# Same-engine ordering between the two halves of the chunked LRU recurrence, in a raw-semaphore LRU + top-1 MoE kernel

A Trainium2 kernel in raw Bass, reviewed for correctness before it was run.

## The reference

~~~python
import numpy as np
import jax
import jax.numpy as jnp
def _softmax(x, axis=-1):
    return jax.nn.softmax(x, axis=axis)
def _gelu(x):
    return jax.nn.gelu(x, approximate=True)
def _silu(x):
    return jax.nn.silu(x)
def _sigmoid(x):
    return jax.nn.sigmoid(x)
def _layernorm(x, axis=-1, eps=1e-05):
    m = jnp.mean(x, axis=axis, keepdims=True)
    v = jnp.var(x, axis=axis, keepdims=True)
    return (x - m) / jnp.sqrt(v + eps)
def _scatter_add(tgt, idx, src, axis=0):
    return tgt.at[idx].add(src)
def _segment_sum(src, seg, n):
    return jax.ops.segment_sum(src, seg, n)
kernel_name = 'mk_recurrent_d1_jaxref_r8_36e326'
def setup_inputs(seed: int=0):
    np.random.seed(seed)
    _w = jnp.asarray
    def _L0_attn_setup():
        import jax, jax.numpy as jnp
        import numpy as np
        B, T, D_IN, D = (16, 256, 128, 128)
        LN_EPS = 1e-05
        def _lru_forward(x, W_in, b_in, params_log, W_mid, b_mid, w1_w, w1_b, w2_w, w2_b, ln_g, ln_b):
            u = jnp.einsum('btd,edh->ebth', x, W_in) + b_in[:, None, None, :]
            in_r, in_i, o = (u[0], u[1], u[2])
            p = jnp.exp(params_log)
            nu, theta, gamma = (p[0], p[1], p[2])
            lam = jnp.exp(jax.lax.complex(-nu, theta))
            uc = jax.lax.complex(gamma * in_r, gamma * in_i)
            f = jnp.broadcast_to(lam, uc.shape)
            def combine(a, b):
                fa, ua = a
                fb, ub = b
                return (fa * fb, fb * ua + ub)
            _, h = jax.lax.associative_scan(combine, (f, uc), axis=1)
            hidden = jnp.concatenate([h[:, -1, :].real, h[:, -1, :].imag], axis=-1)[None]
            hri = jnp.stack([h.real, h.imag])
            out2 = jnp.einsum('ebtd,edh->ebth', hri, W_mid) + b_mid[:, None, None, :]
            out = out2[0] - out2[1] + o
            y = jax.nn.gelu(out @ w1_w + w1_b, approximate=False)
            y = y @ w2_w + w2_b + out
            mean = jnp.mean(y, axis=-1, keepdims=True)
            var = jnp.var(y, axis=-1, keepdims=True)
            y = (y - mean) * jax.lax.rsqrt(var + LN_EPS) * ln_g + ln_b
            return (y, hidden)
        def _reference_tuple_inner(x, W_in, b_in, params_log, W_mid, b_mid, w1_w, w1_b, w2_w, w2_b, ln_g, ln_b):
            return _lru_forward(x, W_in, b_in, params_log, W_mid, b_mid, w1_w, w1_b, w2_w, w2_b, ln_g, ln_b)
        key = jax.random.key(seed)
        ks = jax.random.split(key, 13)
        s_in = 1.0 / np.sqrt(D_IN)
        s_d = 1.0 / np.sqrt(D)
        x = jax.random.normal(ks[0], (B, T, D_IN), jnp.float32)
        W_in = jax.random.uniform(ks[1], (3, D_IN, D), jnp.float32, -s_in, s_in)
        b_in = jax.random.uniform(ks[2], (3, D), jnp.float32, -s_in, s_in)
        r_min, r_max = (0.9, 0.999)
        u1 = jax.random.uniform(ks[3], (D,), jnp.float32)
        u2 = jax.random.uniform(ks[4], (D,), jnp.float32)
        nu_log = jnp.log(-0.5 * jnp.log(u1 * (r_max ** 2 - r_min ** 2) + r_min ** 2))
        theta_log = jnp.log(u2 * 2.0 * np.pi)
        lam_abs = jnp.exp(-jnp.exp(nu_log))
        gamma_log = jnp.log(jnp.sqrt(1.0 - lam_abs ** 2))
        params_log = jnp.stack([nu_log, theta_log, gamma_log])
        W_mid = jax.random.uniform(ks[5], (2, D, D), jnp.float32, -s_d, s_d)
        b_mid = jax.random.uniform(ks[6], (2, D), jnp.float32, -s_d, s_d)
        w1_w = jax.random.uniform(ks[7], (D, D), jnp.float32, -s_d, s_d)
        w1_b = jax.random.uniform(ks[8], (D,), jnp.float32, -s_d, s_d)
        w2_w = jax.random.uniform(ks[9], (D, D), jnp.float32, -s_d, s_d)
        w2_b = jax.random.uniform(ks[10], (D,), jnp.float32, -s_d, s_d)
        ln_g = jnp.ones((D,), jnp.float32)
        ln_b = jnp.zeros((D,), jnp.float32)
        return {'x': x, 'W_in': W_in, 'b_in': b_in, 'params_log': params_log, 'W_mid': W_mid, 'b_mid': b_mid, 'w1_w': w1_w, 'w1_b': w1_b, 'w2_w': w2_w, 'w2_b': w2_b, 'ln_g': ln_g, 'ln_b': ln_b}
    _L0_attn_in = _L0_attn_setup()
    def _L0_ffn_setup():
        import jax, jax.numpy as jnp
        import numpy as np
        D = 128
        H = 512
        E = 8
        B, N = (2, 256)
        key = jax.random.key(seed)
        ks = jax.random.split(key, 5)
        x = jax.random.normal(ks[0], (B, N, D), dtype=jnp.float32)
        W1 = jax.random.normal(ks[1], (E, D, H), dtype=jnp.float32) / np.sqrt(D)
        W2 = jax.random.normal(ks[2], (E, H, D), dtype=jnp.float32) / np.sqrt(H)
        Wg = jax.random.normal(ks[3], (D, E), dtype=jnp.float32) / np.sqrt(D)
        bg = jax.random.normal(ks[4], (E,), dtype=jnp.float32) * 0.01
        return {'x': x, 'W1': W1, 'W2': W2, 'Wg': Wg, 'bg': bg}
    _L0_ffn_in = _L0_ffn_setup()
    _d = {'L0_attn_x': _L0_attn_in['x'], 'L0_attn_W_in': _L0_attn_in['W_in'], 'L0_attn_b_in': _L0_attn_in['b_in'], 'L0_attn_params_log': _L0_attn_in['params_log'], 'L0_attn_W_mid': _L0_attn_in['W_mid'], 'L0_attn_b_mid': _L0_attn_in['b_mid'], 'L0_attn_w1_w': _L0_attn_in['w1_w'], 'L0_attn_w1_b': _L0_attn_in['w1_b'], 'L0_attn_w2_w': _L0_attn_in['w2_w'], 'L0_attn_w2_b': _L0_attn_in['w2_b'], 'L0_attn_ln_g': _L0_attn_in['ln_g'], 'L0_attn_ln_b': _L0_attn_in['ln_b'], 'L0_ffn_W1': _L0_ffn_in['W1'], 'L0_ffn_W2': _L0_ffn_in['W2'], 'L0_ffn_Wg': _L0_ffn_in['Wg'], 'L0_ffn_bg': _L0_ffn_in['bg']}
    _x0 = _d['L0_attn_x']
    _d['L0_attn_x'] = jax.random.normal(jax.random.fold_in(jax.random.key(seed), 1), (16, 256, 128), dtype=_x0.dtype)
    del _x0
    return _d
def reference(L0_attn_x, L0_attn_W_in, L0_attn_b_in, L0_attn_params_log, L0_attn_W_mid, L0_attn_b_mid, L0_attn_w1_w, L0_attn_w1_b, L0_attn_w2_w, L0_attn_w2_b, L0_attn_ln_g, L0_attn_ln_b, L0_ffn_W1, L0_ffn_W2, L0_ffn_Wg, L0_ffn_bg):
    def _L0_attn_ref(x, W_in, b_in, params_log, W_mid, b_mid, w1_w, w1_b, w2_w, w2_b, ln_g, ln_b):
        import jax, jax.numpy as jnp
        import numpy as np
        B, T, D_IN, D = (16, 256, 128, 128)
        LN_EPS = 1e-05
        def _lru_forward(x, W_in, b_in, params_log, W_mid, b_mid, w1_w, w1_b, w2_w, w2_b, ln_g, ln_b):
            u = jnp.einsum('btd,edh->ebth', x, W_in) + b_in[:, None, None, :]
            in_r, in_i, o = (u[0], u[1], u[2])
            p = jnp.exp(params_log)
            nu, theta, gamma = (p[0], p[1], p[2])
            lam = jnp.exp(jax.lax.complex(-nu, theta))
            uc = jax.lax.complex(gamma * in_r, gamma * in_i)
            f = jnp.broadcast_to(lam, uc.shape)
            def combine(a, b):
                fa, ua = a
                fb, ub = b
                return (fa * fb, fb * ua + ub)
            _, h = jax.lax.associative_scan(combine, (f, uc), axis=1)
            hidden = jnp.concatenate([h[:, -1, :].real, h[:, -1, :].imag], axis=-1)[None]
            hri = jnp.stack([h.real, h.imag])
            out2 = jnp.einsum('ebtd,edh->ebth', hri, W_mid) + b_mid[:, None, None, :]
            out = out2[0] - out2[1] + o
            y = jax.nn.gelu(out @ w1_w + w1_b, approximate=False)
            y = y @ w2_w + w2_b + out
            mean = jnp.mean(y, axis=-1, keepdims=True)
            var = jnp.var(y, axis=-1, keepdims=True)
            y = (y - mean) * jax.lax.rsqrt(var + LN_EPS) * ln_g + ln_b
            return (y, hidden)
        def _reference_tuple_inner(x, W_in, b_in, params_log, W_mid, b_mid, w1_w, w1_b, w2_w, w2_b, ln_g, ln_b):
            return _lru_forward(x, W_in, b_in, params_log, W_mid, b_mid, w1_w, w1_b, w2_w, w2_b, ln_g, ln_b)
        return _reference_tuple_inner(x, W_in, b_in, params_log, W_mid, b_mid, w1_w, w1_b, w2_w, w2_b, ln_g, ln_b)[0]
    def _L0_ffn_ref(x, W1, W2, Wg, bg):
        import jax, jax.numpy as jnp
        import numpy as np
        D = 128
        H = 512
        E = 8
        B, N = (2, 256)
        b, n, d = x.shape
        e = Wg.shape[1]
        xf = x.reshape(b * n, d)
        logits = xf @ Wg + bg
        one_hot = jax.nn.one_hot(jnp.argmax(logits, axis=-1), e, dtype=x.dtype)
        h = jax.nn.gelu(jnp.einsum('td,edh->eth', xf, W1), approximate=True)
        y = jnp.einsum('eth,ehd->etd', h, W2)
        out = jnp.einsum('etd,te->td', y, one_hot)
        return out.reshape(b, n, d)
    x = L0_attn_x
    xn = _layernorm(x, axis=-1)
    s = _L0_attn_ref(xn, L0_attn_W_in, L0_attn_b_in, L0_attn_params_log, L0_attn_W_mid, L0_attn_b_mid, L0_attn_w1_w, L0_attn_w1_b, L0_attn_w2_w, L0_attn_w2_b, L0_attn_ln_g, L0_attn_ln_b)
    g = _silu(_L0_ffn_ref(xn, L0_ffn_W1, L0_ffn_W2, L0_ffn_Wg, L0_ffn_bg))
    x = x + s * g
    return x
_drawn_inputs = setup_inputs
def setup_inputs(seed=0):
    import zlib
    import numpy as np
    out = dict(_drawn_inputs(seed))
    spreads = {'L0_attn_ln_g': (1.0, 0.2), 'L0_attn_ln_b': (0.0, 0.1)}
    factors = {'L0_attn_w1_b': 6.279}
    for name, (base, spread) in spreads.items():
        noise = np.random.default_rng([zlib.crc32(name.encode()), seed]).standard_normal(out[name].shape)
        drawn = base * np.exp(spread * noise) if base else spread * noise
        out[name] = jnp.asarray(drawn.astype(out[name].dtype))
    for name, factor in factors.items():
        out[name] = (out[name] * factor).astype(out[name].dtype)
    return out
~~~

## The kernel before

This version failed with a data race:

~~~text
RaceCondition: Single-core race (core 0)
WRITE(ra) without proper synchronization with prior op READ(ra) which is DVE instruction #264, but this WRITE is only synchronized with DVE instructions through #263.
Prior Instruction I-1078 : DVE TensorTensor wait:S[dve_step]>=179 out=[dt.float32@carry_set+1:[[2048, 128], [64, 8], [1, 63]]] in=[dt.float32@ra_set:[[512, 128], [64, 8], [1, 63]], dt.float32@rb_set:[[512, 128], [64, 8], [1, 63]]] op=AluOpType.subtract 
Current Instruction I-1085 : DVE TensorScalarPtr wait:S[vin_done]>=2 out=[dt.float32@ra_set:[[512, 128], [1, 512]]] in=[dt.float32@bank6_set:[[512, 128], [1, 512]], dt.float32@vbias_set:[[2, 128], [1, 1]], dt.float32@cosk_set:[[64, 128], [0, 8], [1, 64]]] op0=AluOpType.add reverse0=False op1=AluOpType.mult reverse1=False apply_transpose=False is_tensor_scalar_addr=False is_scalar_tensor_tensor=True is_tensor_tensor_scan=False negate_second_output=False  update:S[dve_step]++1
~~~

~~~python
from contextlib import ExitStack
import concourse.bass as bass
from concourse import mybir
P = 128
F32 = mybir.dt.float32
BF16 = mybir.dt.bfloat16
I32 = mybir.dt.int32
ALU = mybir.AluOpType
ACT = mybir.ActivationFunctionType
AX_X = mybir.AxisListType.X
CH = 4
EPS = 1e-5
TWO_PI_HI = 6.28125
TWO_PI_LO = 6.283185307179586 - TWO_PI_HI
def lru_moe(nc, x, W_small, columns, rows, W1, W2, Wg, bg, out):
    B, T, D = x.shape
    _, E, H = W1.shape
    NB = B * T // (P * CH)
    NT = NB * CH
    K = T // CH
    HALF = NB // 2
    BPH = B // 2
    HC = H // P
    NTILE = NT + E - 1
    NTOK = B * T
    RW = D + 4
    RING = 4
    NBLK = 2 * CH
    HEAD = 6
    ROUNDS = (NTILE - 1 - HEAD) // RING
    assert D == P and K * 2 == P and H == 512 and E == 8
    xs_dram = nc.dram_tensor("sorted_rows", (NTILE * P, RW), F32, kind="Internal").ap()
    gate_dram = nc.dram_tensor("gate_rows", (NTOK + RING * P, D), F32, kind="Internal").ap()
    ctx = ExitStack()
    with ctx:
        def sb(name, shape, dt=F32):
            return ctx.enter_context(nc.sbuf_tensor(name, shape, dt))
        def sem(name):
            return ctx.enter_context(nc.semaphore(name))
        bank = [ctx.enter_context(nc.psum_tensor(f"bank{i}", [P, 512], F32)) for i in range(8)]
        x_sb = sb("x_sb", [P, NB, CH, D])
        xn = sb("xn", [P, NT, RW])
        xnT = sb("xnT", [P, CH, NB * P])
        w_small = sb("w_small", [P, 7, D])
        wi, wm, w1s, w2s = w_small[:, 0:3, :], w_small[:, 3:5, :], w_small[:, 5, :], w_small[:, 6, :]
        wg = sb("wg", [P, E])
        up_w = sb("up_w", [P, E * H])
        down_w = sb("down_w", [P, E * HC * D])
        cols_sb = sb("cols_sb", [P, 10])
        plog, bin_c, bmid_c = cols_sb[:, 0:3], cols_sb[:, 3:6], cols_sb[:, 6:8]
        w1b_c, w2b_c = cols_sb[:, 8:9], cols_sb[:, 9:10]
        g_row = sb("g_row", [P, D])
        b_row = sb("b_row", [P, D])
        bg_row = sb("bg_row", [P, E])
        ident = sb("ident", [P, P])
        tri = sb("tri", [P, P], BF16)
        ones_b = sb("ones_b", [P, P], BF16)
        ones_f = sb("ones_f", [P, E * (NT + 1)])
        neg_half = sb("neg_half", [P, NT])
        e_minus = sb("e_minus", [P, E])
        tile_at = sb("tile_at", [P, NTILE])
        fill = sb("fill", [P, RING, RW])
        pexp = sb("pexp", [P, 3])
        mag = sb("mag", [P, 2])
        ang = sb("ang", [P, 8])
        angi = sb("angi", [P, 1], I32)
        cs = sb("cs", [P, 2])
        lam = sb("lam", [P, CH + 1, 2])
        glam = sb("glam", [P, CH + 1, 3])
        phas = sb("phas", [P, 16, 2])
        tmp1 = sb("tmp1", [P, 16])
        vbias = sb("vbias", [P, 2])
        cosk = sb("cosk", [P, K])
        sink = sb("sink", [P, K])
        decay = sb("decay", [P, 512])
        wT = sb("wT", [P, 2, D])
        tv = sb("tv", [P, CH - 1, 2, D])
        v_w = sb("v_w", [P, CH, 2, D])
        b_w = sb("b_w", [P, CH + 1, D])
        c_w = sb("c_w", [P, CH + 1, D])
        m_w = sb("m_w", [P, CH, D])
        wtmp = sb("wtmp", [P, 2, 5 * D])
        bm = sb("bm", [P, 1])
        obias = sb("obias", [P, CH])
        st = sb("st", [P, NT, 6])
        mv = sb("mv", [P, NT, 2])
        veps = sb("veps", [P, NT])
        rstd = sb("rstd", [P, NT])
        lg = sb("lg", [P, NT, E])
        cand = sb("cand", [P, NT, E])
        top = sb("top", [P, NT])
        pick = sb("pick", [P, NT])
        onehot = sb("onehot", [P, E, NT], BF16)
        totals = sb("totals", [P, E, NT])
        cnt = sb("cnt", [P, E])
        cnti = sb("cnti", [P, E], I32)
        aug = sb("aug", [P, E, NT + 1])
        base = sb("base", [P, E, NT + 1])
        posm = sb("posm", [P, E, NT])
        slot_f = sb("slot_f", [P, NT])
        slot = sb("slot", [P, NT], I32)
        tcmp = sb("tcmp", [P, NTILE, E - 1])
        tex_f = sb("tex_f", [P, NTILE])
        tex = sb("tex", [P, NTILE], I32)
        ra = sb("ra", [P, 512])
        rb = sb("rb", [P, 512])
        rc = sb("rc", [P, 512])
        rd = sb("rd", [P, 512])
        gs = sb("gs", [P, 2, 512])
        carry = sb("carry", [P, 2, NB * P])
        outT = sb("outT", [P, 4, 512])
        g1 = sb("g1", [P, 2, 512])
        yT = sb("yT", [P, 2, 512])
        fst = sb("fst", [P, NT, 6])
        fmv = sb("fmv", [P, NT, 2])
        fveps = sb("fveps", [P, NT])
        frstd = sb("frstd", [P, NT])
        s_sb = sb("s_sb", [P, NB, CH, D])
        xs_in = sb("xs_in", [P, RING, RW])
        xsT = sb("xsT", [P, 2, P])
        hid = sb("hid", [P, 2, H])
        hidT = sb("hidT", [P, 2, H])
        th = sb("th", [P, 2, D])
        gate = sb("gate", [P, RING, D])
        token = sb("token", [P, NTILE], I32)
        gate_in = sb("gate_in", [P, NB, CH, D])
        x_in = [sem(f"x_in{i}") for i in range(NB)]
        par_in = sem("par_in")
        win_in = sem("win_in")
        wmid_in = sem("wmid_in")
        row_in = sem("row_in")
        up_in = sem("up_in")
        down_in = sem("down_in")
        const_ready = sem("const_ready")
        pool_step = sem("pool_step")
        dve_step = sem("dve_step")
        act_step = sem("act_step")
        fill_ready = sem("fill_ready")
        filled = sem("filled")
        exp_ready = sem("exp_ready")
        ang_ready = sem("ang_ready")
        cs_ready = sem("cs_ready")
        wT_done = sem("wT_done")
        wT_ready = sem("wT_ready")
        tv_ready = sem("tv_ready")
        vT_done = sem("vT_done")
        v_ready = sem("v_ready")
        bc_ready = sem("bc_ready")
        m_done = sem("m_done")
        m_ready = sem("m_ready")
        stat_ready = sem("stat_ready")
        rstd_ready = sem("rstd_ready")
        xn_ready = sem("xn_ready")
        xT_done = sem("xT_done")
        xT_ready = sem("xT_ready")
        logits_done = sem("logits_done")
        onehot_ready = sem("onehot_ready")
        count_done = sem("count_done")
        slot_ready = sem("slot_ready")
        tex_ready = sem("tex_ready")
        vin_done = sem("vin_done")
        rot_read = sem("rot_read")
        carry_ready = sem("carry_ready")
        o_done = sem("o_done")
        outT_ready = sem("outT_ready")
        w1_done = sem("w1_done")
        g1_ready = sem("g1_ready")
        w2_done = sem("w2_done")
        y_ready = sem("y_ready")
        yT_done = sem("yT_done")
        fstat_ready = sem("fstat_ready")
        frstd_ready = sem("frstd_ready")
        z_ready = sem("z_ready")
        s_ready = sem("s_ready")
        sorted_out = sem("sorted_out")
        xs_ld = [sem(f"xs_ld{i}") for i in range(RING)]
        xsT_done = sem("xsT_done")
        xsT_ready = sem("xsT_ready")
        up_done = sem("up_done")
        hid_ready = sem("hid_ready")
        hidT_done = sem("hidT_done")
        hidT_ready = sem("hidT_ready")
        down_done = sem("down_done")
        th_ready = sem("th_ready")
        gate_ready = sem("gate_ready")
        gate_out = [sem(f"gate_out{i}") for i in range(RING)]
        gate_ld = [sem(f"gate_ld{i}") for i in range(NB)]
        prod_ready = sem("prod_ready")
        sum_ready = sem("sum_ready")
        stored = sem("stored")
        ps_wT = bank[4]
        ps_vT = [bank[5], bank[6]]
        ps_x = [bank[0], bank[1]]
        ps_lg = bank[2]
        ps_rt = bank[3]
        ps_v = [[bank[4], bank[5]], [bank[6], bank[7]]]
        ps_m, ps_mb = bank[0], bank[1]
        ps_o = [bank[0], bank[1]]
        ps_1 = [bank[2], bank[3]]
        ps_2 = [bank[6], bank[7]]
        ps_y = [bank[4], bank[5]]
        ps_xs = bank[0]
        ps_up = [bank[1], bank[2]]
        ps_hT = [bank[3], bank[4]]
        ps_dn = [bank[5], bank[6]]
        x_dram = x.rearrange("b t d -> (b t) d").rearrange("(g p j) d -> g p j d", p=P, j=CH)
        out_dram = out.rearrange("b t d -> (b t) d").rearrange("(g p j) d -> g p j d", p=P, j=CH)
        gate_v = gate_dram[0:NTOK, :].rearrange("(g p j) d -> g p j d", p=P, j=CH)
        def tok(bb, j):
            return xnT[:, j, bb * P:(bb + 1) * P]
        def bk(ap):
            return ap.rearrange("p (b k) -> p b k", k=K)
        def over_b(tab, n=K):
            return tab.unsqueeze(1).broadcast_to([P, BPH, n])
        block = ctx.enter_context(nc.Block())
        @block.sync
        def _(sp):
            for bb in range(NB):
                sp.dma_start(x_sb[:, bb, :, :], x_dram[bb]).then_inc(x_in[bb], 16)
            sp.wait_ge(fill_ready, 1)
            rounds = NTILE // RING
            whole = rounds * RING * P
            for u in range(RING):
                sp.dma_start(xs_dram[0:whole, :].rearrange("(i u p) c -> u p i c", u=RING, p=P)[u],
                             fill[:, u, :].unsqueeze(1).broadcast_to([P, rounds, RW])).then_inc(filled, 16)
            sp.dma_start(xs_dram[whole:NTILE * P, :].rearrange("(u p) c -> p u c", p=P),
                         fill[:, 0:NTILE - rounds * RING, :]).then_inc(filled, 16)
            sp.dma_start(up_w[:, :], W1.rearrange("d e h -> d (e h)")).then_inc(up_in, 16)
            sp.dma_start(down_w[:, :], W2.rearrange("p e c d -> p (e c d)")).then_inc(down_in, 16)
            sp.wait_ge(sorted_out, 16 * NT)
            def load(t, r):
                sp.dma_start(xs_in[:, r, :], xs_dram[bass.ds(t * P, P), :]).then_inc(xs_ld[r], 16)
            for t in range(RING):
                load(t, t)
            rounds = NTILE // RING - 1
            with sp.Fori(0, rounds) as i:
                for u in range(RING):
                    sp.wait_ge(xsT_ready, i * RING + u + 1)
                    load(i * RING + u + RING, u)
            for t in range((rounds + 1) * RING, NTILE):
                sp.wait_ge(xsT_ready, t - RING + 1)
                load(t, t % RING)
            for r in range(RING):
                sp.wait_ge(gate_out[r], 16 * ((NTILE - r + RING - 1) // RING))
            for bb in range(NB):
                sp.dma_start(gate_in[:, bb, :, :], gate_v[bb]).then_inc(gate_ld[bb], 16)
            for bb in range(NB):
                sp.wait_ge(sum_ready, bb + 1)
                sp.dma_start(out_dram[bb], x_sb[:, bb, :, :]).then_inc(stored, 16)
            sp.wait_ge(stored, 16 * NB)
        @block.gpsimd
        def _(pool):
            count = [0]
            def link(ins):
                count[0] += 1
                ins.then_inc(pool_step, 1)
                pool.wait_ge(pool_step, count[0])
            nc.gpsimd.memset(neg_half[:], -0.5)
            nc.gpsimd.memset(tri[:], 1.0)
            nc.gpsimd.memset(ones_b[:], 1.0)
            nc.gpsimd.memset(ones_f[:], 1.0)
            nc.gpsimd.memset(fill[:], 0.0)
            nc.gpsimd.memset(carry[:], 0.0)
            link(nc.gpsimd.memset(ident[:], 0.0))
            nc.gpsimd.affine_select(out=ident[:], in_=ident[:], compare_op=ALU.not_equal, fill=1.0,
                                    base=0, pattern=[[1, P]], channel_multiplier=-1)
            nc.gpsimd.affine_select(out=tri[:], in_=tri[:], compare_op=ALU.is_gt, fill=0.0,
                                    base=0, pattern=[[1, P]], channel_multiplier=-1)
            nc.gpsimd.iota(e_minus[:], pattern=[[1, E]], base=-E, channel_multiplier=0,
                           allow_small_or_imprecise_dtypes=True)
            nc.gpsimd.iota(tile_at[:], pattern=[[P, NTILE]], base=0, channel_multiplier=0,
                           allow_small_or_imprecise_dtypes=True)
            nc.gpsimd.iota(xn[:, :, D:RW].bitcast(I32), pattern=[[P * CH, NB], [1, CH], [0, RW - D]],
                           base=0, channel_multiplier=CH).then_inc(const_ready, 1)
            nc.gpsimd.iota(fill[:, :, D:RW].bitcast(I32), pattern=[[P, RING], [0, RW - D]],
                           base=NTOK, channel_multiplier=1).then_inc(fill_ready, 1)
            for bb in range(NB):
                n = slice(bb * CH, (bb + 1) * CH)
                pool.wait_ge(stat_ready, bb + 1)
                link(nc.gpsimd.tensor_scalar(veps[:, n], mv[:, n, 1], EPS, None, ALU.add))
                nc.gpsimd.tensor_tensor(rstd[:, n], veps[:, n], neg_half[:, n], ALU.pow).then_inc(rstd_ready, 1)
            pool.wait_ge(filled, 16 * (RING + 1))
            pool.wait_ge(slot_ready, 1)
            for n in range(NT):
                nc.gpsimd.indirect_dma_start(out=xs_dram, out_offset=bass.IndirectOffsetOnAxis(ap=slot[:, n:n + 1], axis=0),
                                             in_=xn[:, n, :], in_offset=None).then_inc(sorted_out, 16)
            def affine(b):
                hf, j = divmod(b, CH)
                z = s_sb[:, hf * HALF:(hf + 1) * HALF, j, :]
                pool.wait_ge(z_ready, b + 1)
                link(nc.gpsimd.tensor_tensor(z, z, g_row[:].unsqueeze(1).broadcast_to([P, HALF, D]), ALU.mult))
                nc.gpsimd.tensor_tensor(z, z, b_row[:].unsqueeze(1).broadcast_to([P, HALF, D]),
                                        ALU.add).then_inc(s_ready, 1)
            pool.wait_ge(row_in, 16 * 3)
            link(nc.gpsimd.tensor_scalar(g_row[:], g_row[:], 0.5, None, ALU.mult))
            link(nc.gpsimd.tensor_scalar(b_row[:], b_row[:], 0.5, None, ALU.mult))
            for b in range(NBLK):
                pool.wait_ge(fstat_ready, b + 1)
                n = slice(b * HALF, (b + 1) * HALF)
                link(nc.gpsimd.tensor_scalar(fveps[:, n], fmv[:, n, 1], EPS, None, ALU.add))
                nc.gpsimd.tensor_tensor(frstd[:, n], fveps[:, n], neg_half[:, n], ALU.pow).then_inc(frstd_ready, 1)
                if b >= 1:
                    affine(b - 1)
            affine(NBLK - 1)
            for t in range(NTILE):
                pool.wait_ge(gate_ready, t + 1)
                nc.gpsimd.indirect_dma_start(out=gate_dram, out_offset=bass.IndirectOffsetOnAxis(ap=token[:, t:t + 1], axis=0),
                                             in_=gate[:, t % RING, :], in_offset=None).then_inc(gate_out[t % RING], 16)
            for bb in range(NB):
                pool.wait_ge(prod_ready, bb + 1)
                nc.gpsimd.tensor_tensor(x_sb[:, bb, :, :], x_sb[:, bb, :, :], gate_in[:, bb, :, :],
                                        ALU.add).then_inc(sum_ready, 1)
        @block.scalar
        def _(act):
            act.dma_start(cols_sb[:, :], columns).then_inc(par_in, 16)
            act.dma_start(w_small[:, 0:3, :], W_small[:, 0:3, :]).then_inc(win_in, 16)
            act.dma_start(wg[:, :], Wg).then_inc(win_in, 16)
            act.dma_start(w_small[:, 3:7, :], W_small[:, 3:7, :]).then_inc(wmid_in, 16)
            act.dma_start(bg_row[:, :], bg.rearrange("(a d) -> a d", a=1).broadcast_to([P, E])).then_inc(row_in, 16)
            act.dma_start(g_row[:, :], rows[0:1, :].broadcast_to([P, D])).then_inc(row_in, 16)
            act.dma_start(b_row[:, :], rows[1:2, :].broadcast_to([P, D])).then_inc(row_in, 16)
            act.wait_ge(par_in, 16)
            nc.scalar.activation(pexp[:], plog, ACT.Exp).then_inc(act_step, 1)
            act.wait_ge(act_step, 1)
            nc.scalar.activation(mag[:, 0:1], pexp[:, 0:1], ACT.Exp, scale=-1.0)
            nc.scalar.activation(mag[:, 1:2], pexp[:, 0:1], ACT.Exp, scale=-float(CH)).then_inc(exp_ready, 1)
            act.wait_ge(ang_ready, 1)
            nc.scalar.activation(cs[:], ang[:, 4:6], ACT.Sin).then_inc(cs_ready, 1)
            act.wait_ge(wT_done, 1)
            nc.scalar.copy(wT[:, :, :], ps_wT[:, 0:2 * D]).then_inc(wT_ready, 1)
            def evac_x(bb):
                act.wait_ge(xT_done, bb + 1)
                nc.scalar.copy(xnT[:, :, bb * P:(bb + 1) * P],
                               ps_x[bb % 2][:, :].rearrange("p (j c) -> p j c", j=CH)).then_inc(xT_ready, 1)
            for bb in range(NB):
                evac_x(bb)
            act.wait_ge(vT_done, 1)
            nc.scalar.copy(v_w[:, 1:3, :, :], ps_vT[0][:, :])
            nc.scalar.copy(v_w[:, 3, :, :], ps_vT[1][:, 0:2 * D]).then_inc(v_ready, 1)
            for b in range(NBLK + 1):
                if b < NBLK:
                    act.wait_ge(o_done, b + 1)
                    if b >= 4:
                        act.wait_ge(y_ready, b - 3)
                    nc.scalar.activation(outT[:, b % 4, :], ps_o[b % 2][:, :], ACT.Identity,
                                         bias=obias[:, b % CH:b % CH + 1]).then_inc(outT_ready, 1)
                if b >= 1:
                    k = b - 1
                    act.wait_ge(w1_done, k + 1)
                    if k >= 2:
                        act.wait_ge(w2_done, k - 1)
                    nc.scalar.activation(g1[:, k % 2, :], ps_1[k % 2][:, :], ACT.Gelu,
                                         bias=w1b_c[:, 0:1]).then_inc(g1_ready, 1)
            def hidden(t, s):
                r2 = s % 2
                act.wait_ge(up_done, t + 1)
                if s >= 2:
                    act.wait_ge(hidT_done, t - 1)
                nc.scalar.activation(hid[:, r2, :], ps_up[r2][:, :], ACT.Gelu_apprx_tanh).then_inc(hid_ready, 1)
            def tanh(t, s):
                r2 = s % 2
                act.wait_ge(down_done, t + 1)
                nc.scalar.activation(th[:, r2, :], ps_dn[r2][:, 0:D], ACT.Tanh, scale=0.5).then_inc(th_ready, 1)
            def step(t, s):
                if s < NTILE:
                    hidden(t, s)
                if s >= 2:
                    tanh(t - 2, s - 2)
            for t in range(HEAD):
                step(t, t)
            with act.Fori(0, ROUNDS) as i:
                for u in range(RING):
                    step(i * RING + HEAD + u, HEAD + u)
            for t in range(HEAD + ROUNDS * RING, NTILE + 2):
                step(t, t)
        @block.vector
        def _(dve):
            count = [0]
            def mark(ins):
                count[0] += 1
                ins.then_inc(dve_step, 1)
            def settle():
                dve.wait_ge(dve_step, count[0])
            def link(ins):
                mark(ins)
                settle()
            V = nc.vector
            pl, ql = lambda l: lam[:, l, 0:1], lambda l: lam[:, l, 1:2]
            def cmul(dst, a, b):
                mark(V.tensor_tensor(tmp1[:, 0:2], a, b, ALU.mult))
                mark(V.tensor_tensor(tmp1[:, 2:3], a[:, 0:1], b[:, 1:2], ALU.mult))
                link(V.tensor_tensor(tmp1[:, 3:4], a[:, 1:2], b[:, 0:1], ALU.mult))
                mark(V.tensor_tensor(dst[:, 0:1], tmp1[:, 0:1], tmp1[:, 1:2], ALU.subtract))
                link(V.tensor_tensor(dst[:, 1:2], tmp1[:, 2:3], tmp1[:, 3:4], ALU.add))
            dve.wait_ge(exp_ready, 1)
            link(V.tensor_scalar(ang[:, 0:1], pexp[:, 1:2], 1.0 / 6.283185307179586, None, ALU.mult))
            link(V.tensor_copy(angi[:], ang[:, 0:1]))
            link(V.tensor_copy(ang[:, 1:2], angi[:]))
            link(V.scalar_tensor_tensor(out=ang[:, 2:3], in0=ang[:, 1:2], scalar=-TWO_PI_HI, in1=pexp[:, 1:2],
                                        op0=ALU.mult, op1=ALU.add))
            link(V.scalar_tensor_tensor(out=ang[:, 3:4], in0=ang[:, 1:2], scalar=-TWO_PI_LO, in1=ang[:, 2:3],
                                        op0=ALU.mult, op1=ALU.add))
            link(V.tensor_scalar(ang[:, 4:5], ang[:, 3:4], 3.1415925, -3.1415925, ALU.min, ALU.max))
            link(V.tensor_scalar(ang[:, 6:7], ang[:, 4:5], -1.0, None, ALU.mult))
            link(V.tensor_tensor(ang[:, 7:8], ang[:, 4:5], ang[:, 6:7], ALU.max))
            V.tensor_scalar(ang[:, 5:6], ang[:, 7:8], -1.0, 1.5707963267948966,
                            ALU.mult, ALU.add).then_inc(ang_ready, 1)
            def stats(bb):
                dve.wait_ge(x_in[bb], 16)
                for j in range(CH):
                    mark(V.bn_stats(st[:, bb * CH + j, :], x_sb[:, bb, j, :]))
                settle()
                for j in range(CH):
                    last = V.bn_aggr(mv[:, bb * CH + j, :], st[:, bb * CH + j, :])
                last.then_inc(stat_ready, 1)
            def normalise(bb):
                dve.wait_ge(rstd_ready, bb + 1)
                for j in range(CH):
                    n = bb * CH + j
                    last = V.tensor_scalar(xn[:, n, 0:D], x_sb[:, bb, j, :], mv[:, n, 0:1], rstd[:, n:n + 1],
                                           ALU.subtract, ALU.mult)
                last.then_inc(xn_ready, 1)
            stats(0)
            for bb in range(1, NB):
                stats(bb)
                normalise(bb - 1)
            normalise(NB - 1)
            dve.wait_ge(cs_ready, 1)
            mark(V.memset(lam[:, 0, 0:1], 1.0))
            mark(V.memset(lam[:, 0, 1:2], 0.0))
            mark(V.tensor_scalar(pl(1), cs[:, 1:2], mag[:, 0:1], None, ALU.mult))
            mark(V.tensor_scalar(ql(1), cs[:, 0:1], mag[:, 0:1], None, ALU.mult))
            mark(V.tensor_copy(phas[:, 8, 0:1], cs[:, 1:2]))
            link(V.tensor_copy(phas[:, 8, 1:2], cs[:, 0:1]))
            for l in range(1, CH):
                cmul(lam[:, l + 1, :], lam[:, l, :], lam[:, 1, :])
            dve.wait_ge(wT_ready, 1)
            for l in range(1, CH):
                mark(V.tensor_scalar(wtmp[:, 0, l * D:(l + 1) * D], wT[:, 1, :], ql(l), None, ALU.mult))
                link(V.tensor_scalar(wtmp[:, 1, l * D:(l + 1) * D], wT[:, 1, :], pl(l), None, ALU.mult))
                V.scalar_tensor_tensor(out=tv[:, l - 1, 0, :], in0=wT[:, 0, :], scalar=pl(l),
                                       in1=wtmp[:, 0, l * D:(l + 1) * D], op0=ALU.mult, op1=ALU.subtract)
                last = V.scalar_tensor_tensor(out=tv[:, l - 1, 1, :], in0=wT[:, 0, :], scalar=ql(l),
                                              in1=wtmp[:, 1, l * D:(l + 1) * D], op0=ALU.mult, op1=ALU.add)
            last.then_inc(tv_ready, 1)
            dve.wait_ge(logits_done, 1)
            dve.wait_ge(row_in, 16 * 3)
            dve.wait_ge(const_ready, 1)
            link(V.tensor_tensor(lg[:], ps_lg[:, 0:NT * E].rearrange("p (n e) -> p n e", e=E),
                                 bg_row[:].unsqueeze(1).broadcast_to([P, NT, E]), ALU.add))
            link(V.tensor_reduce(top[:], lg[:], AX_X, ALU.max))
            link(V.tensor_tensor(cand[:], lg[:], top[:].unsqueeze(2).broadcast_to([P, NT, E]), ALU.is_equal))
            link(V.tensor_tensor(cand[:], cand[:], e_minus[:].unsqueeze(1).broadcast_to([P, NT, E]), ALU.mult))
            link(V.tensor_reduce(pick[:], cand[:], AX_X, ALU.min))
            V.tensor_tensor(onehot[:], pick[:].unsqueeze(1).broadcast_to([P, E, NT]),
                            e_minus[:].unsqueeze(2).broadcast_to([P, E, NT]), ALU.is_equal).then_inc(onehot_ready, 1)
            dve.wait_ge(count_done, 1)
            before = ps_rt[:, 0:E * NT].rearrange("p (e n) -> p e n", e=E)
            mark(V.tensor_copy(aug[:, :, 1:NT + 1], ps_rt[:, E * NT:2 * E * NT].rearrange("p (e n) -> p e n", e=E)))
            settle()
            link(V.tensor_reduce(cnt[:], aug[:, :, 1:NT + 1], AX_X, ALU.add))
            link(V.tensor_scalar(cnti[:], cnt[:], float(P - 1), None, ALU.add))
            link(V.tensor_scalar(cnti[:], cnti[:], 7, 7, ALU.logical_shift_right, ALU.logical_shift_left))
            mark(V.memset(aug[:, 0, 0:1], 0.0))
            link(V.tensor_tensor(aug[:, 1:E, 0], cnti[:, 0:E - 1], cnt[:, 0:E - 1], ALU.subtract))
            link(V.tensor_tensor_scan(base[:].rearrange("p e n -> p (e n)"), ones_f[:],
                                      aug[:].rearrange("p e n -> p (e n)"), 0.0, ALU.mult, ALU.add))
            link(V.tensor_tensor(posm[:], before, base[:, :, 0:NT], ALU.add))
            link(V.tensor_tensor(posm[:], posm[:], onehot[:], ALU.mult))
            link(V.tensor_reduce(slot_f[:], posm[:].rearrange("p e n -> p n e"), AX_X, ALU.add))
            V.tensor_copy(slot[:], slot_f[:]).then_inc(slot_ready, 1)
            link(V.tensor_tensor(tcmp[:], tile_at[:].unsqueeze(2).broadcast_to([P, NTILE, E - 1]),
                                 base[:, 1:E, 0].unsqueeze(1).broadcast_to([P, NTILE, E - 1]), ALU.is_ge))
            link(V.tensor_reduce(tex_f[:], tcmp[:], AX_X, ALU.add))
            V.tensor_scalar(tex[:], tex_f[:], float(H), None, ALU.mult).then_inc(tex_ready, 1)
            link(V.tensor_reduce(tmp1[:, 4:6], lam[:, 0:CH, :].rearrange("p l c -> p c l"), AX_X, ALU.add))
            cmul(vbias[:, 0:2], bin_c[:, 0:2], tmp1[:, 4:6])
            cmul(phas[:, 9, :], phas[:, 8, :], phas[:, 8, :])
            cmul(phas[:, 0, :], phas[:, 9, :], phas[:, 9, :])
            mark(V.memset(cosk[:, 0:1], 1.0))
            link(V.memset(sink[:, 0:1], 0.0))
            n, s = 1, 0
            while n < K:
                c_n, s_n = phas[:, s, 0:1], phas[:, s, 1:2]
                mark(V.tensor_scalar(ra[:, 0:n], sink[:, 0:n], s_n, None, ALU.mult))
                link(V.tensor_scalar(rb[:, 0:n], sink[:, 0:n], c_n, None, ALU.mult))
                mark(V.scalar_tensor_tensor(out=sink[:, n:2 * n], in0=cosk[:, 0:n], scalar=s_n, in1=rb[:, 0:n],
                                            op0=ALU.mult, op1=ALU.add))
                link(V.scalar_tensor_tensor(out=cosk[:, n:2 * n], in0=cosk[:, 0:n], scalar=c_n, in1=ra[:, 0:n],
                                            op0=ALU.mult, op1=ALU.subtract))
                if 2 * n < K:
                    cmul(phas[:, s + 1, :], phas[:, s, :], phas[:, s, :])
                n, s = 2 * n, s + 1
            link(V.tensor_scalar(decay[:], ones_f[:, 0:1].broadcast_to([P, 512]), mag[:, 1:2], None, ALU.mult))
            link(V.memset(bk(decay[:])[:, :, 0:1], 0.0))
            dve.wait_ge(wmid_in, 16)
            mark(V.tensor_scalar(glam[:, :, 0:2], lam[:, :, :], pexp[:, 2:3], None, ALU.mult))
            settle()
            link(V.tensor_scalar(glam[:, :, 2:3], glam[:, :, 1:2], -1.0, None, ALU.mult))
            for l in range(CH + 1):
                mark(V.tensor_scalar(wtmp[:, 0, l * D:(l + 1) * D], wm[:, 1, :], glam[:, l, 1:2], None, ALU.mult))
                mark(V.tensor_scalar(wtmp[:, 1, l * D:(l + 1) * D], wm[:, 1, :], glam[:, l, 0:1], None, ALU.mult))
            settle()
            for l in range(CH + 1):
                V.scalar_tensor_tensor(out=b_w[:, l, :], in0=wm[:, 0, :], scalar=glam[:, l, 0:1],
                                       in1=wtmp[:, 0, l * D:(l + 1) * D], op0=ALU.mult, op1=ALU.subtract)
                last = V.scalar_tensor_tensor(out=c_w[:, l, :], in0=wm[:, 0, :], scalar=glam[:, l, 2:3],
                                              in1=wtmp[:, 1, l * D:(l + 1) * D], op0=ALU.mult, op1=ALU.subtract)
            last.then_inc(bc_ready, 1)
            link(V.tensor_tensor(bm[:], bmid_c[:, 0:1], bmid_c[:, 1:2], ALU.subtract))
            link(V.tensor_tensor(bm[:], bm[:], bin_c[:, 2:3], ALU.add))
            def recurrence(hf):
                vr, vi = ps_v[hf][0], ps_v[hf][1]
                br, bi = vbias[:, 0:1], vbias[:, 1:2]
                dve.wait_ge(vin_done, hf + 1)
                for dst, src, b, tab in ((ra, vr, br, cosk), (rb, vi, bi, sink), (rc, vi, bi, cosk), (rd, vr, br, sink)):
                    mark(V.scalar_tensor_tensor(out=bk(dst[:]), in0=bk(src[:]), scalar=b, in1=over_b(tab[:]),
                                                op0=ALU.add, op1=ALU.mult))
                settle()
                mark(V.tensor_tensor(ra[:], ra[:], rb[:], ALU.add))
                mark(V.tensor_tensor(rc[:], rc[:], rd[:], ALU.subtract))
                settle()
                mark(V.tensor_tensor_scan(gs[:, 0, :], decay[:], ra[:], 0.0, ALU.mult, ALU.add))
                link(V.tensor_tensor_scan(gs[:, 1, :], decay[:], rc[:], 0.0, ALU.mult, ALU.add))
                for dst, c, tab in ((ra, 0, cosk), (rb, 1, sink), (rc, 0, sink), (rd, 1, cosk)):
                    mark(V.tensor_tensor(bk(dst[:]), bk(gs[:, c, :]), over_b(tab[:]), ALU.mult))
                settle()
                cols = slice(hf * 512, (hf + 1) * 512)
                V.tensor_tensor(bk(carry[:, 0, cols])[:, :, 1:K], bk(ra[:])[:, :, 0:K - 1],
                                bk(rb[:])[:, :, 0:K - 1], ALU.subtract)
                last = V.tensor_tensor(bk(carry[:, 1, cols])[:, :, 1:K], bk(rc[:])[:, :, 0:K - 1],
                                       bk(rd[:])[:, :, 0:K - 1], ALU.add)
                last.then_inc(carry_ready, 1)
            recurrence(0)
            dve.wait_ge(m_done, 1)
            V.tensor_tensor(m_w[:, 0, :], ps_m[:, 0:D], wi[:, 2, :], ALU.add)
            V.tensor_copy(m_w[:, 1:CH, :], ps_m[:, D:CH * D])
            V.tensor_tensor_scan(obias[:], ones_f[:, 0:CH], ps_mb[:, 0:CH], bm[:, 0:1],
                                 ALU.mult, ALU.add).then_inc(m_ready, 1)
            recurrence(1)
            for b in range(2, NBLK + 4):
                k = b - 2
                if k < NBLK:
                    dve.wait_ge(w2_done, k + 1)
                    if k >= 2:
                        dve.wait_ge(yT_done, k - 1)
                    V.scalar_tensor_tensor(out=yT[:, k % 2, :], in0=ps_2[k % 2][:, :], scalar=w2b_c[:, 0:1],
                                           in1=outT[:, k % 4, :], op0=ALU.add, op1=ALU.add).then_inc(y_ready, 1)
                k = b - 4
                if k >= 0:
                    hf, j = divmod(k, CH)
                    dve.wait_ge(frstd_ready, k + 1)
                    for q in range(HALF):
                        n = k * HALF + q
                        last = V.tensor_scalar(s_sb[:, hf * HALF + q, j, :], ps_y[k % 2][:, q * P:(q + 1) * P],
                                               fmv[:, n, 0:1], frstd[:, n:n + 1], ALU.subtract, ALU.mult)
                    last.then_inc(z_ready, 1)
                k = b - 3
                if 0 <= k < NBLK:
                    dve.wait_ge(yT_done, k + 1)
                    for q in range(HALF):
                        mark(V.bn_stats(fst[:, k * HALF + q, :], ps_y[k % 2][:, q * P:(q + 1) * P]))
                    settle()
                    for q in range(HALF):
                        last = V.bn_aggr(fmv[:, k * HALF + q, :], fst[:, k * HALF + q, :])
                    last.then_inc(fstat_ready, 1)
            def evac_x(t, s):
                dve.wait_ge(xsT_done, t + 1)
                V.tensor_copy(token[:, bass.ds(t, 1)], xs_in[:, s % RING, D:D + 1].bitcast(I32))
                V.tensor_copy(xsT[:, s % 2, :], ps_xs[:, (s % RING) * P:(s % RING + 1) * P]).then_inc(xsT_ready, 1)
            def evac_h(t, s):
                r2 = s % 2
                dve.wait_ge(hidT_done, t + 1)
                V.tensor_copy(hidT[:, r2, :], ps_hT[r2][:, :]).then_inc(hidT_ready, 1)
            def silu2(t, s, rnd):
                dve.wait_ge(th_ready, t + 1)
                if s >= RING:
                    dve.wait_ge(gate_out[s % RING], rnd * 16)
                V.scalar_tensor_tensor(out=gate[:, s % RING, :], in0=th[:, s % 2, :], scalar=1.0,
                                       in1=ps_dn[s % 2][:, 0:D], op0=ALU.add, op1=ALU.mult).then_inc(gate_ready, 1)
            def step(t, s, rnd):
                if s + 1 < NTILE:
                    evac_x(t + 1, s + 1)
                if 0 <= s - 1 < NTILE:
                    evac_h(t - 1, s - 1)
                if s >= 2:
                    silu2(t - 2, s - 2, rnd)
            evac_x(0, 0)
            for t in range(HEAD):
                step(t, t, (t - 2) // RING)
            with dve.Fori(0, ROUNDS) as i:
                for u in range(RING):
                    step(i * RING + HEAD + u, HEAD + u, i + (HEAD + u - 2) // RING)
            for t in range(HEAD + ROUNDS * RING, NTILE + 2):
                step(t, t, (t - 2) // RING)
            for bb in range(NB):
                dve.wait_ge(gate_ld[bb], 16)
                dve.wait_ge(s_ready, NBLK)
                V.tensor_tensor(gate_in[:, bb, :, :], gate_in[:, bb, :, :], s_sb[:, bb, :, :],
                                ALU.mult).then_inc(prod_ready, 1)
        @block.tensor
        def _(pe):
            mm, tr = nc.tensor.matmul, nc.tensor.transpose
            pe.wait_ge(const_ready, 1)
            pe.wait_ge(win_in, 16 * 2)
            tr(ps_wT[:, 0:D], wi[:, 0, :], ident[:])
            tr(ps_wT[:, D:2 * D], wi[:, 1, :], ident[:]).then_inc(wT_done, 1)
            def logits(bb):
                pe.wait_ge(xT_ready, bb + 1)
                for j in range(CH):
                    n = bb * CH + j
                    last = mm(ps_lg[:, n * E:(n + 1) * E], tok(bb, j), wg[:], start=True, stop=True)
                return last
            for bb in range(NB):
                pe.wait_ge(xn_ready, bb + 1)
                for j in range(CH):
                    last = tr(ps_x[bb % 2][:, j * P:(j + 1) * P], xn[:, bb * CH + j, 0:D], ident[:])
                last.then_inc(xT_done, 1)
                if bb >= 1:
                    logits(bb - 1)
            logits(NB - 1).then_inc(logits_done, 1)
            pe.wait_ge(tv_ready, 1)
            for i in range(2 * (CH - 1)):
                l, c = divmod(i, 2)
                last = tr(ps_vT[i // 4][:, (i % 4) * D:(i % 4 + 1) * D], tv[:, l, c, :], ident[:])
            last.then_inc(vT_done, 1)
            pe.wait_ge(onehot_ready, 1)
            hot = onehot[:].rearrange("p e n -> p (e n)")
            mm(ps_rt[:, 0:E * NT], tri[:], hot, start=True, stop=True)
            mm(ps_rt[:, E * NT:2 * E * NT], ones_b[:], hot, start=True, stop=True).then_inc(count_done, 1)
            pe.wait_ge(v_ready, 1)
            for hf in range(2):
                for c in range(2):
                    for i in range(CH):
                        w = wi[:, c, :] if i == CH - 1 else v_w[:, CH - 1 - i, c, :]
                        last = mm(ps_v[hf][c][:, :], w, xnT[:, i, hf * 512:(hf + 1) * 512],
                                  start=(i == 0), stop=(i == CH - 1))
                last.then_inc(vin_done, 1)
            pe.wait_ge(bc_ready, 1)
            pe.wait_ge(wT_ready, 1)
            mm(ps_m[:, :], wT[:, 0, :], b_w[:, 0:CH, :].rearrange("p l d -> p (l d)"), start=True, stop=False)
            mm(ps_m[:, :], wT[:, 1, :], c_w[:, 0:CH, :].rearrange("p l d -> p (l d)"), start=False, stop=True)
            for l in range(CH):
                mm(ps_mb[:, l:l + 1], b_w[:, l, :], bin_c[:, 0:1], start=True, stop=False)
                last = mm(ps_mb[:, l:l + 1], c_w[:, l, :], bin_c[:, 1:2], start=False, stop=True)
            last.then_inc(m_done, 1)
            pe.wait_ge(m_ready, 1)
            def out_block(b):
                hf, j = divmod(b, CH)
                cols = slice(hf * 512, (hf + 1) * 512)
                if b >= 2:
                    pe.wait_ge(outT_ready, b - 1)
                for i in range(j + 1):
                    mm(ps_o[b % 2][:, :], m_w[:, j - i, :], xnT[:, i, cols], start=(i == 0), stop=False)
                pe.wait_ge(carry_ready, hf + 1)
                mm(ps_o[b % 2][:, :], b_w[:, j + 1, :], carry[:, 0, cols], start=False, stop=False)
                mm(ps_o[b % 2][:, :], c_w[:, j + 1, :], carry[:, 1, cols], start=False, stop=True).then_inc(o_done, 1)
            for b in range(NBLK + 3):
                if b < NBLK:
                    out_block(b)
                k = b - 1
                if 0 <= k < NBLK:
                    pe.wait_ge(outT_ready, k + 1)
                    mm(ps_1[k % 2][:, :], w1s, outT[:, k % 4, :], start=True, stop=True).then_inc(w1_done, 1)
                k = b - 2
                if 0 <= k < NBLK:
                    pe.wait_ge(g1_ready, k + 1)
                    if k < 2:
                        pe.wait_ge(carry_ready, 2)
                    else:
                        pe.wait_ge(y_ready, k - 1)
                    mm(ps_2[k % 2][:, :], w2s, g1[:, k % 2, :], start=True, stop=True).then_inc(w2_done, 1)
                k = b - 3
                if 0 <= k < NBLK:
                    pe.wait_ge(y_ready, k + 1)
                    if k >= 2:
                        pe.wait_ge(z_ready, k - 1)
                    for q in range(HALF):
                        last = tr(ps_y[k % 2][:, q * P:(q + 1) * P], yT[:, k % 2, q * P:(q + 1) * P], ident[:])
                    last.then_inc(yT_done, 1)
            pe.wait_ge(tex_ready, 1)
            pe.wait_ge(up_in, 16)
            pe.wait_ge(down_in, 16)
            pe.wait_ge(outT_ready, NBLK)
            pe.wait_ge(g1_ready, NBLK)
            pe.wait_ge(z_ready, NBLK)
            def transpose_x(t, s, rnd):
                r = s % RING
                pe.wait_ge(xs_ld[r], rnd * 16 + 16)
                tr(ps_xs[:, r * P:(r + 1) * P], xs_in[:, r, 0:D], ident[:]).then_inc(xsT_done, 1)
            def expert(t):
                return pe.value_load(tex[0:1, bass.ds(t, 1)], min_val=0, max_val=(E - 1) * H)
            def up(t, s):
                e = expert(t)
                pe.wait_ge(xsT_ready, t + 1)
                mm(ps_up[s % 2][:, :], xsT[:, s % 2, :], up_w[:, bass.ds(e, H)], start=True, stop=True).then_inc(up_done, 1)
            def transpose_h(t, s):
                pe.wait_ge(hid_ready, t + 1)
                for c in range(HC):
                    last = tr(ps_hT[s % 2][:, c * P:(c + 1) * P], hid[:, s % 2, c * P:(c + 1) * P], ident[:])
                last.then_inc(hidT_done, 1)
            def down(t, s):
                e = expert(t)
                pe.wait_ge(hidT_ready, t + 1)
                if s >= 2:
                    pe.wait_ge(gate_ready, t - 1)
                for c in range(HC):
                    last = mm(ps_dn[s % 2][:, 0:D], hidT[:, s % 2, c * P:(c + 1) * P],
                              down_w[:, bass.ds(e + c * D, D)], start=(c == 0), stop=(c == HC - 1))
                last.then_inc(down_done, 1)
            def step(t, s, rnd):
                if s + 1 < NTILE:
                    transpose_x(t + 1, s + 1, rnd)
                if s < NTILE:
                    up(t, s)
                if 0 <= s - 1 < NTILE:
                    transpose_h(t - 1, s - 1)
                if s >= 2:
                    down(t - 2, s - 2)
            transpose_x(0, 0, 0)
            for t in range(HEAD):
                step(t, t, (t + 1) // RING)
            with pe.Fori(0, ROUNDS) as i:
                for u in range(RING):
                    step(i * RING + HEAD + u, HEAD + u, i + (HEAD + u + 1) // RING)
            for t in range(HEAD + ROUNDS * RING, NTILE + 2):
                step(t, t, (t + 1) // RING)
def kernel(L0_attn_x, L0_attn_W_in, L0_attn_b_in, L0_attn_params_log, L0_attn_W_mid, L0_attn_b_mid,
           L0_attn_w1_w, L0_attn_w1_b, L0_attn_w2_w, L0_attn_w2_b, L0_attn_ln_g, L0_attn_ln_b,
           L0_ffn_W1, L0_ffn_W2, L0_ffn_Wg, L0_ffn_bg):
    import numpy as np
    import concourse.bacc as bacc
    from concourse.bass_utils import run_bass_kernel_spmd
    E, H, D = L0_ffn_W2.shape
    laid_out = {
        "x": L0_attn_x,
        "w_small": np.concatenate([L0_attn_W_in, L0_attn_W_mid, L0_attn_w1_w[None], L0_attn_w2_w[None]]
                                  ).transpose(1, 0, 2),
        "columns": np.concatenate([L0_attn_params_log, L0_attn_b_in, L0_attn_b_mid, L0_attn_w1_b[None],
                                   L0_attn_w2_b[None]]).transpose(1, 0),
        "rows": np.stack([L0_attn_ln_g, L0_attn_ln_b]),
        "w1": np.asarray(L0_ffn_W1).transpose(1, 0, 2),
        "w2": np.asarray(L0_ffn_W2).reshape(E, H // P, P, D).transpose(2, 0, 1, 3),
        "wg": L0_ffn_Wg,
        "bg": L0_ffn_bg,
    }
    nc = bacc.Bacc("TRN2", target_bir_lowering=False, num_devices=1)
    arrays, args = {}, []
    for name, value in laid_out.items():
        a = np.ascontiguousarray(value)
        arrays[f"{name}_dram"] = a
        args.append(nc.dram_tensor(f"{name}_dram", a.shape, mybir.dt.from_np(a.dtype), kind="ExternalInput").ap())
    out = nc.dram_tensor("out_dram", L0_attn_x.shape, F32, kind="ExternalOutput").ap()
    lru_moe(nc, *args, out)
    r = run_bass_kernel_spmd(nc, [arrays], core_ids=[0])
    return r.results[0]["out_dram"]
~~~

## The change

The vector engine runs the rotated-frame recurrence twice, once per half of the batch, through the shared work tiles `ra`, `rb`, `rc` and `rd`. The second pass now waits for the first pass's `carry_ready` increment before it overwrites those tiles. The increment already exists for the tensor engine, so no further semaphore is needed, and the unused `rot_read` is dropped.

~~~diff
--- before.py
+++ after.py
@@ -158,9 +158,8 @@
         count_done = sem("count_done")
         slot_ready = sem("slot_ready")
         tex_ready = sem("tex_ready")
         vin_done = sem("vin_done")
-        rot_read = sem("rot_read")
         carry_ready = sem("carry_ready")
         o_done = sem("o_done")
         outT_ready = sem("outT_ready")
         w1_done = sem("w1_done")
@@ -512,8 +511,10 @@
             def recurrence(hf):
                 vr, vi = ps_v[hf][0], ps_v[hf][1]
                 br, bi = vbias[:, 0:1], vbias[:, 1:2]
                 dve.wait_ge(vin_done, hf + 1)
+                if hf:
+                    dve.wait_ge(carry_ready, hf)
                 for dst, src, b, tab in ((ra, vr, br, cosk), (rb, vi, bi, sink), (rc, vi, bi, cosk), (rd, vr, br, sink)):
                     mark(V.scalar_tensor_tensor(out=bk(dst[:]), in0=bk(src[:]), scalar=b, in1=over_b(tab[:]),
                                                 op0=ALU.add, op1=ALU.mult))
                 settle()
~~~

## The check

The check is the build for the chip, then a run in the instruction-level simulator with its race detector on. The run must end, and the outputs must be finite and agree with the reference within bounds. The ways it can end:

A. it passes
B. a data race: two accesses to the same memory (SBUF, PSUM or DRAM) that nothing orders, a PSUM bank conflict among them
C. a semaphore race: a wait that different increments can meet, or an increment or clear that is not ordered with a wait and can change what the wait sees
D. deadlock or hang: instructions wait on each other for ever, whether the build finds the cycle, the simulator stops, or the run times out
E. NaN or inf turns up in an output or on the way
F. wrong values: finite, but they differ from the reference by more than the check allows
G. a read of memory that was never written or still holds another tile's data, or an access out of bounds
H. the build refuses the kernel: no space, an operand or instruction that the hardware rules do not allow, or a check of the builder such as low-precision accumulation
I. the chip stops the program with an error

## The review, before the run

**The reported race.** In `recurrence(0)` the last two operations read `ra`/`rb` and then `rc`/`rd`. Only the second carries `last.then_inc(carry_ready, 1)`. The detector numbers DVE work in order: the reader was #264 and the writer was synchronised through #263. Waiting for the increment on #265 therefore covers both readers and all four work tiles. The Trainium skill's VectorE page says the pipeline drain alone does not make a same-engine read-after-write safe; here the detector reported a write after a read on the same engine, so an explicit wait is the right kind of fix.

**Can the new wait hang or be ambiguous?** Only DVE increments `carry_ready`, once per pass. At `hf=1` the wait is for 1, and pass 0 was issued earlier on the same queue. PE's waits for 1 and 2 are unchanged.

**Rest of `recurrence(1)`.**
- `gs` was last read by the four multiplies that pass 0 settled.
- `carry` columns 512–1023 are disjoint from those PE may be reading.
- Banks 6 and 7 are not rewritten until `pe.wait_ge(carry_ready, 2)`.

**Output pipeline (8 blocks).**
- `outT`: four slots; ACT waits `y_ready` at `b-3`, so block b-4 has been consumed.
- `g1`: guarded by `w2_done` at `k-1`.
- `ps_1`: PE has already waited `g1_ready` for k-2 in the previous step.
- `ps_2`: guarded by `y_ready` at `k-1`.
- `yT`: guarded by `yT_done` at `k-1`.
- `ps_y`: guarded by `z_ready` at `k-1`.
- `fmv`/`frstd`: the path DVE → Pool → DVE is closed by `fstat_ready` and `frstd_ready`.
- Pool's `affine(b-1)` needs z(b-1), which DVE issues before stats(b), so there is no cycle.

**MoE counts.** NT=32, NTILE=39, ROUNDS=8, so the dynamic loop covers tiles 6–37 and the tail covers 38–40.
- The static parity and ring index agree with the dynamic tile because each round advances by 4.
- SP loads tiles 0–3, then 4–35, then 36–38.
- `gate_out` totals are 10, 10, 10 and 9, matching the formula.
- `xsT`, `hid`, `hidT`, `th`, `ps_up`, `ps_hT` and `ps_dn` each have a chain back to the reader two tiles earlier.
- Padding rows of tile t go to trash group t%4. Reuse is ordered by `gate_out[t%4]`.

**Uninitialised reads.** Every `xs_dram` row is filled before the scatter, and every real token row of `gate_dram` is written once. Column k=0 of `carry` comes from the Pool memset.

**Numerics.** The signs of `b_w`, `c_w` and `m_w`, the lam powers, the rotation out of and back into the frame, the bias scan and the 0.5 split of silu all match the reference. Each `ps_mb` column finishes its accumulation pair before the next `start=True`. The angle reduction assumes that the float-to-int copy rounds to nearest.

**Least trusted place: `ps_xs = bank[0]`.** Four transpose slots share one bank. `transpose_x(1)` follows `transpose_x(0)` after waiting only for `xs_ld[1]`. Meanwhile DVE `evac_x(0)` may be reading slot 0. In steady state `transpose_x(t+1)` waits for nothing that implies `evac_x(t)` has finished. The columns are disjoint, and each slot's own reuse is safe because `evac_x(t-3)` precedes `up(t-3)`. At byte granularity there is no race.

The skill's PSUM page says a collision is by bank and quadrant, even with disjoint columns. A bank-level check would therefore object here, and bank 7 stands free. Every other double-buffered PSUM result alternates whole banks, and the code that ran before the reported race gives no evidence either way. The leftover `rot_read` hints that an earlier form ordered this reuse with its own semaphore, so the later phases may already have run.

The reported hazard is closed and no byte-level overlap remains unordered.

Chances: A 0.63, B 0.26, C 0.01, D 0.02, E 0.01, F 0.04, G 0.01, H 0.01, I 0.01.

Forecast: A

## The result

The version failed with a data race.

~~~text
PsumBankConflict: PSUM bank conflict (core 0): DVE READ(bank0) and the earlier PE WRITE(bank0) both use PSUM bank 0, partitions 0-31, and nothing orders them: the earlier instruction is PE instruction #186 and engine DVE is only synchronized with PE instructions through #185. Two engines may not access one 2048-byte PSUM bank within the same 32-partition quadrant at the same time, reads included and whether or not their bytes overlap (here partitions 0-127 on PE and 0-127 on DVE): the bank is one single-ported RAM per partition and the hardware does not arbitrate. On trn2 the NEFF runs to completion and NRT reports TRAINIUM_NC_ERROR_TYPE_PSUM_COLLISION (NRT_EXEC_COMPLETED_WITH_ERR, code 1004), a colliding read can return corrupted data and a colliding Activation or DVE write is mostly dropped; measured for every pairing of a PE write, an Activation read or write and a DVE read or write in one block, clean across quadrants and across banks. Order the two with a semaphore wait, or put them on different banks. (neuron-cc's scheduler fences such pairs, in a pass concourse does not run; Tile serializes the accesses to each PSUM bank.)
Prior Instruction I-1668 :  PE Matmult wait:S[xs_ld1]>=16 out=[dt.float32@bank0_set+128:[[512, 128], [1, 128]]] in=[dt.float32@ident_set:[[128, 128], [1, 128]], dt.float32@xs_in_set+132:[[528, 128], [1, 128]]] start_tensor_calc=True stop_tensor_calc=True is_transpose=True tile_size=(128, 128) tile_position=(0, 0)  update:S[xsT_done]++1
Current Instruction I-1248 : DVE TensorCopy out=[dt.float32@xsT_set:[[256, 128], [1, 128]]] in=[dt.float32@bank0_set:[[512, 128], [1, 128]]]  update:S[xsT_ready]++1
~~~

## The repair

A later version passed the same check. Against the failing version:

~~~diff
--- before.py
+++ after.py
@@ -198,7 +198,7 @@
         ps_1 = [bank[2], bank[3]]
         ps_2 = [bank[6], bank[7]]
         ps_y = [bank[4], bank[5]]
-        ps_xs = bank[0]
+        ps_xs = [bank[0], bank[7]]
         ps_up = [bank[1], bank[2]]
         ps_hT = [bank[3], bank[4]]
         ps_dn = [bank[5], bank[6]]
@@ -568,7 +568,7 @@
             def evac_x(t, s):
                 dve.wait_ge(xsT_done, t + 1)
                 V.tensor_copy(token[:, bass.ds(t, 1)], xs_in[:, s % RING, D:D + 1].bitcast(I32))
-                V.tensor_copy(xsT[:, s % 2, :], ps_xs[:, (s % RING) * P:(s % RING + 1) * P]).then_inc(xsT_ready, 1)
+                V.tensor_copy(xsT[:, s % 2, :], ps_xs[s % 2][:, 0:P]).then_inc(xsT_ready, 1)
             def evac_h(t, s):
                 r2 = s % 2
                 dve.wait_ge(hidT_done, t + 1)
@@ -688,7 +688,7 @@
             def transpose_x(t, s, rnd):
                 r = s % RING
                 pe.wait_ge(xs_ld[r], rnd * 16 + 16)
-                tr(ps_xs[:, r * P:(r + 1) * P], xs_in[:, r, 0:D], ident[:]).then_inc(xsT_done, 1)
+                tr(ps_xs[s % 2][:, 0:P], xs_in[:, r, 0:D], ident[:]).then_inc(xsT_done, 1)
             def expert(t):
                 return pe.value_load(tex[0:1, bass.ds(t, 1)], min_val=0, max_val=(E - 1) * H)
             def up(t, s):
~~~

## Which parts matter

Each of these was run through the same check:

- only the part of the repair at lines 571 to 571 (from `V.tensor_copy(xsT[:, s % 2, :], ps_xs[:, (s % RING) * P:(s % RING + 1)`) of the failing version: was refused by the build ("IndexError: too many indices for AP: access pattern is 1-dimensional, but 2 were indexed /   line 755, in kernel: lru_moe(nc, *args, out) /   line 375, in lru_moe: @block.vector")
- only the part of the repair at lines 691 to 691 (from `tr(ps_xs[:, r * P:(r + 1) * P], xs_in[:, r, 0:D], ident[:]).then_inc(x`) of the failing version: was refused by the build ("IndexError: too many indices for AP: access pattern is 1-dimensional, but 2 were indexed /   line 755, in kernel: lru_moe(nc, *args, out) /   line 602, in lru_moe: @block.tensor")
- the repair without its part at lines 201 to 201 (from `ps_xs = bank[0]`) of the failing version: was refused by the build ("IndexError: too many indices for AP: access pattern is 1-dimensional, but 2 were indexed /   line 755, in kernel: lru_moe(nc, *args, out) /   line 375, in lru_moe: @block.vector")

## Why

**The fault.** `ps_xs = bank[0]` puts all four transpose slots of the expert phase into one PSUM bank. PE writes a slot with `tr(ps_xs[:, r * P:(r + 1) * P], xs_in[:, r, 0:D], ident[:]).then_inc(xsT_done, 1)`. DVE reads a slot with `V.tensor_copy(xsT[:, s % 2, :], ps_xs[:, (s % RING) * P:(s % RING + 1) * P])`. The four slots are disjoint columns, but each spans all 128 partitions of bank 0.

**How the message arises.**
- The PE operand `bank0_set+128` is slot 1, and `xs_in_set+132` is ring row 1, since `RW` is 132.
- Its wait, `xs_ld1>=16`, means `rnd` is 0. Tile 5 in the same slot would wait for 32. So PE #186 is `transpose_x(1, 1, 0)`, the first call in PE's `step(0, 0, 0)`.
- `transpose_x(0, 0, 0)` comes directly before it in the code, which fits #185.
- The DVE read at column 0 of bank 0 into row 0 of `xsT` is `evac_x(0, 0)`. Its `dve.wait_ge(xsT_done, t + 1)` asks for 1, which covers #185 only. Tile 4 uses the same slot and row but would wait for 5, which covers #186 too.

After #185, PE goes on to #186 after waiting only for `pe.wait_ge(xs_ld[r], rnd * 16 + 16)`, which concerns the load. The next line that makes PE wait for DVE is `pe.wait_ge(xsT_ready, t + 1)` in `up`, after the second transpose. So the write of tile 1 and the read of tile 0 may overlap in one bank. The same pair, `transpose_x(t + 1)` against `evac_x(t)`, recurs at each step that still transposes a tile.

**The repair.** `ps_xs = [bank[0], bank[7]]`, with both users indexed by `s % 2`, puts neighbouring tiles in different banks. Reuse of a bank two tiles later is ordered by a line that was already there. Before `transpose_x(t + 1)` in step t, PE has run `up(t - 1)`, which waited for `xsT_ready` to reach t. That count includes `evac_x(t - 1)`, the last reader of that bank.

Bank 7 held `ps_2[1]` earlier. Its last reader increments `y_ready` to `NBLK`, and PE waits for that count with `pe.wait_ge(y_ready, k + 1)` before its last output transposes, which closes that use before the expert phase. This is a cure: the conflicting accesses now use separate banks or are ordered.

**What the part runs say.** Each one was refused with "too many indices for AP". The declaration and its two users must change together, because `ps_xs` turns from a tensor into a list. These runs do not weigh one line against another.

**What has nothing to do with it.** The fault stands unchanged in the version before. The added `dve.wait_ge(carry_ready, hf)` addresses the reported `ra` race. That report is gone, and the passing version keeps the wait. `rot_read` was declared and never used.

**Not settled.** Keeping one bank and making `transpose_x(t)` wait for `xsT_ready` to reach t would also order the pair, at the cost of overlap (not run).

## On a chip

Yes, whenever the two accesses overlap in time: the Trainium skill's PSUM page reports that a TensorE write and a VectorE read in one bank and 32-partition quadrant raise `PSUM_COLLISION`, even at disjoint columns, and that colliding reads mostly return wrong data. Here a corrupted read would put wrong values into `xsT`, the input of the expert matmul. Nothing shown measures how often the two would overlap in this kernel.

## The review in hindsight

The review found the cause and chose another letter. It named `ps_xs = bank[0]` as the least trusted place and gave the exact pair, tile 1's transpose against the evacuation of tile 0. It noted that nothing orders them, cited the bank-and-quadrant rule, and pointed at bank 7.

The step that went wrong is the weight put on "At byte granularity there is no race.", which is true as a statement about bytes. Byte overlap was let decide the forecast, although the rule cited in the next paragraph makes disjoint columns irrelevant, and case B as listed includes a PSUM bank conflict. The closing line "no byte-level overlap remains unordered" rests on the same measure.

The second weak step is that `rot_read` "hints that an earlier form ordered this reuse with its own semaphore, so the later phases may already have run." No line uses `rot_read`, so it is no evidence that the expert phase ever ran. The earlier failure stopped in the recurrence, before any expert transpose.

The code decided it without a run: `evac_x(0)` waits for `xsT_done` 1, and `transpose_x(1)` waits only for `xs_ld[1]`. With that pair unordered in one bank, B should have led.

## What to carry to other kernels

In a kernel with hand-written semaphores, check PSUM ordering by bank and 32-partition quadrant, not by bytes: slots in different columns of one bank do not form a double buffer between TensorE and VectorE. For each producer that runs a tile ahead, find the wait that proves the other engine has left that bank; if there is none, the pair is unordered. After a change to alternating banks, look for the same wait at each bank's next reuse. When a change closes one reported race, review the phases after it as code that has not yet been checked.
